# A change to a kernel

A Trainium2 kernel in raw Bass. Each change is traced through the code before it is run; then its result is given, and at the end why.

## The inputs

From the reference program:

~~~python
kernel_name = 'mk_prb_d1_jaxref_r4_2d4126'
~~~

The reference program's inputs, by name, type and shape:

~~~text
L0_attn_x: float32 [8, 512, 256]
L0_attn_W_q: float32 [256, 256]
L0_attn_b_q: float32 [256]
L0_attn_W_k: float32 [256, 256]
L0_attn_b_k: float32 [256]
L0_attn_W_v: float32 [256, 256]
L0_attn_b_v: float32 [256]
L0_attn_W_o: float32 [256, 256]
L0_attn_b_o: float32 [256]
L0_attn_rel_k_table: float32 [5, 16]
L0_attn_rel_v_table: float32 [5, 16]
L0_ffn_W_r: float32 [256, 256]
L0_ffn_W_k: float32 [256, 256]
L0_ffn_W_v: float32 [256, 256]
L0_ffn_mu_r: float32 [256]
L0_ffn_mu_k: float32 [256]
~~~

## The kernel

This version passes the check below. Parts that the changes do not touch are left out, as marked.

~~~python
from contextlib import ExitStack
import concourse.bass as bass
from concourse import mybir
F32 = mybir.dt.float32
F16 = mybir.dt.float16
ALU = mybir.AluOpType
ACT = mybir.ActivationFunctionType
P = 128
HEADS, HD = 16, 16
CH = 2
GROUP = 4
STEPS = 8
# ... lines 13 to 15 left out
M_UNIT = 64.0
MASKED = -1e30
EPS = 1e-5
# ... lines 19 to 25 stand in the diff
    [(0, 1, 0), (0, 3, 384)],
    [(1, 0, 0)],
    [(1, 1, 0), (1, 3, 384)],
    [(0, 2, 0), (1, 2, 256)],
]
# ... lines 31 to 39 stand in the diff
    ("k", 0, 1, 0, 1, [13, 15]),
    ("q", 1, 1, 1, 0, [16, 19]),
    ("heads", 3, -1, 1, 1, [21]),
# ... lines 43 to 58 stand in the diff
    ("ffn_v", 0, 1, 1, 0, [58, 59, 60, 61]),
    ("gate", 1, 1, 1, 1, [61, 62, 63, 63]),
]
BANK_OF = {(what, which): bank for what, which, _, _, bank, _ in JOBS}
class Batch:
    def __init__(self, offset, register=None):
        self.offset, self.register = offset, register
# ... lines 66 to 69 left out
    @property
    def parity(self):
# ... lines 72 to 77 stand in the diff
    def __init__(self, sem, n, first, unit=1):
        self.sem, self.n, self.first, self.unit = sem, n, first, unit
    def after(self, it, pos):
        fixed = (self.n * (it.offset - self.first[0]) + pos - self.first[1] + 1) * self.unit
        if it.register is None:
            return self.sem, max(fixed, 0)
        assert fixed > 0, "an event before the first, in the loop"
        return self.sem, it.register * (2 * self.n * self.unit) + fixed
    def happened(self, it, pos):
        return it.register is not None or (it.offset, pos) >= self.first
def rwkv_attention_block(nc, x, W_q, b_q, W_k, b_k, W_v, b_v, W_o, b_o, rel_k, rel_v, W_r, W_fk, W_fv,
                         mu_r, mu_k, out):
    BATCHES, SEQ, E = x.shape
    TB = SEQ // P
    NG = HEADS // GROUP
# ... lines 93 to 95 left out
    with ExitStack() as ctx:
        def sb(name, shape, dt=F32):
            return ctx.enter_context(nc.sbuf_tensor(name, shape, dt))
        def sem(name):
# ... lines 100 to 117 stand in the diff
        w_sum = [sb(f"w_sum{i}", [P, TB, E]) for i in range(2)]
        stats = sb("stats", [P, TB, 6])
# ... lines 120 to 122 left out
        xf = sb("xf", [P, CH, SEQ + 1])
        dx = sb("dx", [P, CH, SEQ])
        xr = sb("xr", [P, CH, SEQ])
        xk = dx
# ... lines 127 to 132 stand in the diff
        v_prev = [sb(f"v_prev{i}", [P, TB, E]) for i in range(2)]
        v_next = sb("v_next", [P, TB, E])
        ffn_act = sb("ffn_act", [P, CH, SEQ])
        gate = sb("gate", [P, TB, E])
# ... lines 137 to 142 stand in the diff
        m16 = [sb(f"m16_{g}", [P, GROUP, TB], F16) for g in range(NG)]
        mT = sb("mT", [HEADS, P], F16)
        band_arg = [sb(f"band_arg{g}", [P, 2, GROUP, TB]) for g in range(NG)]
# ... lines 146 to 154 left out
        y = sb("y", [P, TB, E])
        yT = sb("yT", [P, CH, SEQ])
        split_q = [nc.dram_tensor(f"split_q{c}", (2 * P, SEQ), F16, kind="Internal").ap() for c in range(CH)]
# ... lines 158 to 167 stand in the diff
        x_loaded = count("x_loaded", 1, (-2, 0), 16)
        ln_step = count("ln_step", 2, (-2, 0))
# ... lines 170 to 178 left out
        k_high = count("k_high", 2, (-1, 0))
        k_low = count("k_low", 2, (-1, 0))
# ... lines 181 to 187 stand in the diff
        v_shifted = count("v_shifted", 3, (-1, 0), 16)
        dx_made = count("dx_made", 2, (-1, 0))
# ... lines 190 to 192 left out
        ffn_k_taken = count("ffn_k_taken", 2, (-1, 0))
        gate_made = count("gate_made", 2, (-1, 0))
        gate_taken = count("gate_taken", 2, (-1, 0))
# ... lines 196 to 206 left out
        m_turned = count("m_turned", 4, (-1, 3))
        m_copied = count("m_copied", 4, (-1, 3))
# ... lines 209 to 216 stand in the diff
        band_values = count("band_values", 4, (0, 1))
# ... lines 218 to 222 left out
        yT_stored = count("yT_stored", 2, (1, 0))
        o_made = count("o_made", 2, (1, 0))
# ... lines 225 to 231 stand in the diff
                if n < 0:
                    n, at = n + len(JOBS), at - 1
                what, _, ahead, pos, b, _ = JOBS[n]
# ... lines 235 to 249 left out
        def max_back(n):
            back = 1
            while MAX_BANK[n - back] != MAX_BANK[n]:
                back += 1
# ... lines 254 to 269 stand in the diff
                k_src = split_k[c][half * P:(half + 1) * P, :]
                sp.wait_ge(*split_stored[c].after(it, 3))
                sp.sem_inc(sp_waited, 1)
                if it.register is not None or it.offset >= 0:
                    sp.wait_ge(*scored.after(it, 10 * g + 9))
                both = "(h r) t -> r h t"
                sp.dma_start(q_stack[g][0:32, :, :], q_src.rearrange(both, r=32)).then_inc(stack_loaded[g].sem, 16)
                sp.dma_start(k_stack[g][0:32, :, :], k_src.rearrange(both, r=32)).then_inc(stack_loaded[g].sem, 16)
                sp.dma_start(k_stack[g][32:64, :, :], k_src.rearrange(both, r=32)).then_inc(stack_loaded[g].sem, 16)
# ... lines 279 to 285 stand in the diff
                        (kh, split_k, 0, k_high), (kl, split_k, 1, k_low))):
                    if n == 0 and (it.register is not None or it.offset >= 0):
                        for g in (2 * c, 2 * c + 1):
                            sp.wait_ge(*stack_loaded[g].after(it if g == 3 else it - 1, 5))
                            sp.sem_inc(sp_waited, 1)
                    sp.wait_ge(*ready.after(it, c))
                    sp.dma_start(dst[c].rearrange("(h l e) t -> h l e t", l=2, e=HD)[:, half, :, :],
                                 src[:, c, :]).then_inc(split_stored[c].sem, 16)
            def body(it):
                nxt, late = it + 1, it - 1
                if it.real(BATCHES):
                    load_stack(late, 3)
                if has_ln(it):
                    if it.register is not None or it.offset > -2:
                        sp.wait_ge(*ln_step.after(late, 0))
                        sp.sem_inc(sp_waited, 1)
                    if it.register is not None or it.offset >= 0:
                        sp.wait_ge(*residual_copied.after(late, 1))
                    ahead = it + 2
# ... lines 305 to 310 stand in the diff
                    store_split(it, 1)
                    load_stack(it, 1)
                if late.real(BATCHES):
                    for j in range(2):
                        sp.wait_ge(*summed.after(it, j))
                        at = late.index()
                        dst = (out_rows[bass.ds(at, 1)].rearrange("o p t e -> p (o t) e")
                               if it.register is not None else out_rows[at])
                        sp.dma_start(dst[:, 2 * j:2 * j + 2, :], w_sum[late.parity][:, 2 * j:2 * j + 2, :]).then_inc(out_stored[j].sem, 16)
                if nxt.real(BATCHES):
# ... lines 321 to 324 left out
                    sp.dma_start(prev[1:113, :, :], v_next[0:112, :, :]).then_inc(v_shifted.sem, 16)
                    sp.dma_start(prev[113:128, :, :], v_next[112:127, :, :]).then_inc(v_shifted.sem, 16)
                    sp.dma_start(prev[0:1, 1:TB, :], v_next[127:128, 0:TB - 1, :]).then_inc(v_shifted.sem, 16)
                    load_stack(it, 2)
            iterations(sp, body)
            for j in range(2):
# ... lines 331 to 344 stand in the diff
            pool.wait_ge(consts_ready, 3)
# ... lines 346 to 357 stand in the diff
            nc.gpsimd.memset(band_prod[:, 1, :, 0:1], 0.0).then_inc(consts_ready, 1)
# ... lines 359 to 364 stand in the diff
                    if s == 0 and it.real(BATCHES):
                        pool.wait_ge(*gate_taken.after(it - 1, 1))
                        pool.sem_inc(pool_waited, 1)
# ... lines 368 to 416 left out
                    if s == 7 and nxt.real(BATCHES):
                        pool.wait_ge(*gate_taken.after(it, 0))
                        pool.sem_inc(pool_waited, 1)
                        g2 = gate[:, 0:2, :]
# ... lines 421 to 440 stand in the diff
                        nc.gpsimd.tensor_tensor(w, w, gate[:, 0:2, :], ALU.add).then_inc(ffn_added.sem, 1)
# ... lines 442 to 455 stand in the diff
                nc.scalar.activation(gate[:, 2 * j:2 * j + 2, :],
                                     spare[BANK_OF["gate", j]][:, :].rearrange("p (t n) -> p t n", t=2),
                                     ACT.Tanh, scale=0.5).then_inc(gate_taken.sem, 1)
            def body(it):
                nxt, late = it + 1, it - 1
                for s in range(STEPS):
                    for k in range(SLOTS):
                        n = SLOTS * s + k
                        if k == 0 and s in TAIL and (it + TAIL[s][0]).real(BATCHES):
                            at, g = it + TAIL[s][0], TAIL[s][1]
# ... lines 466 to 479 stand in the diff
                            act.wait_ge(*split_stored[c].after(late, 3))
                            nc.scalar.activation(qf[:, c, :], src[:, :], ACT.Identity, bias=cols[:, 0, c:c + 1])
                            nc.scalar.activation(qh[:, c, :], src[:, :], ACT.Identity,
                                                 bias=cols[:, 0, c:c + 1]).then_inc(q_taken.sem, 1)
                        if n in (16, 25) and nxt.real(BATCHES):
                            c = n // 25
                            act.wait_ge(*k_made.after(it, c))
                            act.wait_ge(*split_stored[c].after(late, 3))
# ... lines 488 to 515 stand in the diff
                        if n in (48, 54) and nxt.real(BATCHES):
                            c = (n - 48) // 6
                            act.wait_ge(*ffn_k_made.after(it, c))
                            act.wait_ge(*ffn_k_taken.after(late, c))
# ... lines 520 to 537 left out
                        if k in FILL_SLOT and it.real(BATCHES):
# ... lines 539 to 543 left out
                            if f == 4:
                                dst = probs[g % 2][:, i0:i0 + 2, KEY_AT[2]:KEY_AT[2] + 256]
                                src = fill_bank[b][:, :].rearrange("p (h w) -> p h w", h=2)
                            else:
                                h, j, _ = parts[0]
                                dst = probs[g % 2][:, i0 + h, KEY_AT[j]:KEY_AT[j] + 512]
                                src = fill_bank[b][:, :]
                            nc.scalar.activation(dst, src, ACT.Exp, scale=SCALE).then_inc(probs_made.sem, 1)
                if nxt.real(BATCHES):
                    take_gate(it, 1)
# ... lines 554 to 565 stand in the diff
                nc.vector.tensor_tensor(rows[0:1, 1 + n, :].rearrange(per_head, d=HD),
                                        b_k_row[:, :].rearrange(per_head, d=HD),
                                        rel_row[:, r, :].unsqueeze(1).to_broadcast([1, HEADS, HD]), ALU.add)
            nc.vector.tensor_scalar(rows[0:1, 4:6, :], mu_rows[:, :, :], -1.0, 1.0, ALU.mult,
                                    ALU.add).then_inc(rows_ready, 1)
            for r in range(3):
                nc.vector.tensor_tensor(v_bias[:, r, :].rearrange(per_head, d=HD),
# ... lines 573 to 581 stand in the diff
                dve.wait_ge(*heads_turned.after(at, g + 2))
# ... lines 583 to 638 left out
            def shift_band(it, s):
# ... lines 640 to 643 left out
                for n in range(2):
                    last = nc.vector.scalar_tensor_tensor(band_arg[g][:, n], m16[g][:, :, :], M_UNIT,
                                                          pair[:, :, n, :].rearrange("p t h -> p h t"),
                                                          ALU.mult, ALU.add)
                last.then_inc(band_shifted.sem, 1)
            def body(it):
                nxt, late = it + 1, it - 1
# ... lines 651 to 656 stand in the diff
                            (settle_max, shift_band)[k](it, s)
                        if n in (9, 62) and (it + n // 62).real(BATCHES):
                            at, j, pos = (it, 1, 0) if n == 9 else (nxt, 0, 1)
# ... lines 660 to 664 left out
                        if n in (17, 18, 19, 26, 27, 28) and nxt.real(BATCHES):
                            c, part = (n - 17) // 9, (n - 17) % 9
                            src = spare[BANK_OF["k", c]]
                            if part == 0:
                                dve.wait_ge(*k_high.after(it, c))
                                dve.wait_ge(*q_taken.after(it, c))
                                dve.wait_ge(*split_stored[c].after(late, 3))
# ... lines 672 to 678 stand in the diff
                                nc.vector.scalar_tensor_tensor(band_prod[:, 1, c, 1:SEQ], src[:, 0:SEQ - 1],
                                                               cols[:, 3, c:c + 1], qf[:, c, 1:SEQ],
                                                               ALU.add, ALU.mult).then_inc(k_taken.sem, 1)
                        if n in (11, 12, 13, 14) and nxt.real(BATCHES):
                            c = (n - 11) % 2
                            dst, row = (xr, 4) if n < 13 else (xk, 5)
# ... lines 685 to 690 left out
                        if n in (30, 31, 32, 46, 47, 48) and nxt.real(BATCHES):
                            j, r = (n - 30) // 16, (n - 30) % 16
                            src = spare[BANK_OF["v", j]][:, :].rearrange("p (t h d) -> p t h d", t=2, h=HEADS)
# ... lines 694 to 699 left out
                            dst = (v0[nxt.parity][:, ts, :, 0:HD],
                                   v_next[:, ts, :].rearrange("p t (h d) -> p t h d", d=HD),
                                   v_own[nxt.parity][:, ts, :].rearrange("p t (h d) -> p t h d", d=HD))[r]
                            bias = v_bias[:, r, :].rearrange("p (h d) -> p h d", d=HD).unsqueeze(1)
# ... lines 704 to 711 stand in the diff
                            nc.vector.tensor_tensor(w, w,
                                                    spare[BANK_OF["o", j]][:, :].rearrange("p (t n) -> p t n", t=2),
                                                    ALU.add).then_inc(summed.sem, 1)
# ... lines 715 to 717 left out
                            nc.vector.scalar_tensor_tensor(ffn_act[:, c, :], spare[BANK_OF["ffn_k", c]][:, :], 0.0,
                                                           ffn_act[:, c, :], ALU.max, ALU.mult).then_inc(ffn_k_taken.sem, 1)
                        if n in (33, 34, 36, 37) and has_ln(it):
# ... lines 721 to 723 left out
                            last = nc.vector.bn_stats(stats[:, t, :], x_nat[it.parity][:, t, :])
# ... lines 725 to 738 left out
                        if at.real(BATCHES):
                            g, i, qb = pair // 2, 2 * (pair % 2) + k // 4, TB - 1 - k % 4
                            width = P * (qb + 1)
                            dve.wait_ge(*max_scored.after(it, 8 * s + k))
                            dve.sem_inc(dve_waited, 1)
# ... lines 744 to 747 left out
            ln_aggr = count("ln_aggr", 1, (-2, 0))
# ... lines 749 to 771 stand in the diff
                token_blocks = dict(v=(w_v, xf, 1, v_made), o=(w_o, yT, 0, o_made), gate=(w_rT, xr, 0, gate_made),
                                    ffn_v=(w_fvT, ffn_act, 0, ffn_v_made))
# ... lines 774 to 804 left out
                elif what == "heads":
                    pe.wait_ge(*o_taken.after(of, which + 2))
                    for t in range(TB):
                        last = nc.tensor.transpose(dst[:, P * t:P * (t + 1)], oT[:, P * t:P * (t + 1)], ident[:, :])
# ... lines 809 to 814 left out
                elif what == "xf":
                    pe.wait_ge(*xn_made.after(late, 0))
                    for t in range(TB):
                        last = nc.tensor.transpose(dst[:, P * t:P * (t + 1)], xn[:, t, P * which:P * (which + 1)], ident[:, :])
                    last.then_inc(xn_turned.sem, 1)
                elif what == "yT":
                    pe.wait_ge(*y_made.after(late, 5))
# ... lines 822 to 839 stand in the diff
                            if pair % 2 == 0 and k == 0:
                                pe.wait_ge(*stack_loaded[g].after(at if g == 3 else at - 1, 5))
# ... lines 842 to 845 left out
                        if k in FILL_SLOT and it.real(BATCHES):
# ... lines 847 to 851 left out
                            for h, j, col in parts:
                                last = nc.tensor.matmul(fill_bank[b][:, col:col + SEQ - P * j],
                                                        k_stack[g][:, i0 + h, P * j:P * (j + 1)],
                                                        q_stack[g][:, i0 + h, P * j:SEQ], start=True, stop=True)
                            last.then_inc(scored.sem, 1)
                        at = it if s >= 2 else it - 1
                        if k in (2, 5) and at.real(BATCHES):
# ... lines 859 to 865 stand in the diff
                            for i in range(GROUP):
                                last = nc.tensor.matmul(o_bank[32 * i:32 * (i + 1), P * j:SEQ],
# ... lines 868 to 897 left out
~~~

## The check

Each version is built for the chip and then run in the instruction-level simulator with its race detector on. The run must end, and the outputs must be finite and agree with the reference within bounds. A version can fail by a data race, a semaphore race, a deadlock, NaN or inf, wrong values, a read of memory that it has not written, or a refusal by the build. The simulator fills memory that was never written with NaN and refuses most reads of bytes that still belong to an earlier tile.

## Change 1, to the kernel above

~~~diff
--- before.py
+++ after.py
@@ -19,7 +19,6 @@
 ROOT_GUESS = 0x5F3759DF
 NEWTON = 3
 KEY_AT = [768, 0, 512, 384]
-KEY_STEP = 384
 HEAD_COLS = 1280
 FILLS = [
     [(0, 0, 0)],
@@ -31,9 +30,9 @@
 FILL_SLOT = {0: 0, 1: 1, 3: 2, 4: 3, 6: 4}
 MAX_BANK = [n % 3 for n in range(STEPS * SLOTS - 1)] + [1]
 JOBS = [
-    ("heads", 2, -1, 0, 0, [1]),
-    ("xf", 0, 1, 0, 1, [3]),
-    ("xf", 1, 1, 1, 0, [4]),
+    ("xf", 0, 1, 0, 1, [0]),
+    ("xf", 1, 1, 1, 1, [3]),
+    ("heads", 2, -1, 0, 0, [4]),
     ("ffn_v", 1, 0, 0, 1, [5, 6, 7, 8]),
     ("q", 0, 1, 0, 0, [9, 11]),
     ("m", 1, 0, 0, 1, [11]),
@@ -43,16 +42,17 @@
     ("k", 1, 1, 1, 0, [22, 24]),
     ("m", 2, 0, 1, 1, [25]),
     ("v", 0, 1, 0, 1, [27, 28, 29, 29]),
-    ("band", 0, 1, 0, 0, [29]),
-    ("yT", 0, -1, 0, 0, [31]),
+    ("pairs", 0, 1, 0, 0, [29]),
+    ("band", 0, 1, 0, 0, [31]),
+    ("yT", 0, -1, 0, 1, [33]),
     ("yT", 1, -1, 1, 0, [33]),
-    ("heads", 0, 0, 2, 1, [33]),
-    ("o", 0, -1, 0, 0, [35, 36, 37, 38]),
-    ("o", 1, -1, 1, 1, [39, 40, 41, 42]),
+    ("heads", 0, 0, 2, 1, [35]),
+    ("o", 0, -1, 0, 0, [36, 37, 38, 39]),
+    ("o", 1, -1, 1, 1, [40, 41, 42, 43]),
     ("m", 3, 0, 2, 0, [41]),
     ("v", 1, 1, 1, 0, [43, 44, 45, 45]),
     ("ffn_k", 0, 1, 0, 1, [46, 47]),
-    ("heads", 1, 0, 3, 0, [49]),
+    ("heads", 1, 0, 3, 0, [50]),
     ("ffn_k", 1, 1, 1, 1, [51, 53]),
     ("gate", 0, 1, 0, 0, [52, 54, 55, 56]),
     ("m", 0, 1, 3, 1, [58]),
@@ -72,6 +72,8 @@
         return self.offset % 2
     def real(self, batches):
         return self.register is not None or 0 <= self.offset < batches
+    def is_first(self, offset):
+        return self.register is None and self.offset == offset
     def index(self):
         return self.offset if self.register is None else self.register * 2 + self.offset
 class Count:
@@ -100,18 +102,14 @@
             return ctx.enter_context(nc.semaphore(name))
         w_q, w_k, w_v, w_o = (sb(f"w_{n}", [P, CH, E]) for n in "qkvo")
         w_rT, w_fkT, w_fvT = (sb(n, [P, CH, E]) for n in ("w_rT", "w_fkT", "w_fvT"))
-        rows = sb("rows", [1, 6, E])
         rel_row = sb("rel_row", [1, 3, HD])
-        b_k_row = sb("b_k_row", [1, E])
-        mu_rows = sb("mu_rows", [1, 2, E])
         cols = sb("cols", [P, 6, CH])
         rel_v_all = sb("rel_v_all", [P, 3, HD])
-        b_v_all = sb("b_v_all", [P, E])
         b_o_all = sb("b_o_all", [P, E])
         v_bias = sb("v_bias", [P, 3, E])
         ident = sb("ident", [P, P])
         ident16 = sb("ident16", [P, P], F16)
-        head_ones = sb("head_ones", [P, 8])
+        head_ones = sb("head_ones", [P, 32])
         one = sb("one", [1, 1])
         key_mask = sb("key_mask", [P, SEQ])
         x_nat = [sb(f"x_nat{i}", [P, TB, E]) for i in range(2)]
@@ -127,6 +125,7 @@
         qf = sb("qf", [P, CH, SEQ])
         qh, ql, kh, kl = (sb(n, [P, CH, SEQ], F16) for n in ("qh", "ql", "kh", "kl"))
         band_prod = sb("band_prod", [P, 2, CH, SEQ])
+        pair_rows = sb("pair_rows", [P, SEQ])
         band = [sb(f"band{i}", [P, TB, 2, HEADS]) for i in range(2)]
         v0 = [sb(f"v0_{i}", [P, TB, HEADS, 2 * HD]) for i in range(2)]
         v_own = [sb(f"v_own{i}", [P, TB, E]) for i in range(2)]
@@ -137,6 +136,11 @@
         q_stack = [sb(f"q_stack{g}", [P, GROUP, SEQ], F16) for g in range(NG)]
         k_stack = [sb(f"k_stack{g}", [P, GROUP, SEQ], F16) for g in range(NG)]
         probs = [sb(f"probs{i}", [P, GROUP, HEAD_COLS]) for i in range(2)]
+        staging = probs[1][:, :, :].rearrange("p h n -> p (h n)")
+        rows = staging[0:1, 0:6 * E].rearrange("p (r n) -> p r n", n=E)
+        b_k_row = staging[0:1, 6 * E:7 * E]
+        mu_rows = staging[0:1, 7 * E:9 * E].rearrange("p (r n) -> p r n", n=E)
+        b_v_all = staging[:, 9 * E:10 * E]
         spill = [sb(f"spill{i}", [P, SEQ], F16) for i in range(3)]
         mx = [sb(f"mx{g}", [P, GROUP, TB]) for g in range(NG)]
         beside = sb("beside", [P, TB, HEADS])
@@ -158,10 +162,12 @@
         split_k = [nc.dram_tensor(f"split_k{c}", (2 * P, SEQ), F16, kind="Internal").ap() for c in range(CH)]
         bank = [ctx.enter_context(nc.psum_tensor(f"bank{i}", [P, 512], F32)) for i in range(8)]
         max_bank, fill_bank, o_bank, spare = bank[0:3], bank[3:5], bank[5], bank[6:8]
-        weights_in, rows_in = sem("weights_in"), sem("rows_in")
+        weights_in = [sem(f"w_{n}_in") for n in ("q", "k", "v", "o", "ffn")]
+        rows_in = sem("rows_in")
         consts_ready, vconsts_ready, turned_weights, cols_made = (
             sem(n) for n in ("consts_ready", "vconsts_ready", "turned_weights", "cols_made"))
-        setup_taken, rows_ready = sem("setup_taken"), sem("rows_ready")
+        weights_taken, cols_taken, rows_ready, zeros_ready = (
+            sem(n) for n in ("weights_taken", "cols_taken", "rows_ready", "zeros_ready"))
         pool_waited, dve_waited, sp_waited = sem("pool_waited"), sem("dve_waited"), sem("sp_waited")
         def count(name, n, first, unit=1):
             return Count(sem(name), n, first, unit)
@@ -181,7 +187,9 @@
         k_taken = count("k_taken", 2, (-1, 0))
         split_stored = [count(f"split_stored{c}", 4, (-1, 0), 16) for c in range(CH)]
         stack_loaded = [count(f"stack_loaded{g}", 6, (0 if g == 3 else -1, 0), 16) for g in range(NG)]
-        band_summed = count("band_summed", 1, (-1, 0))
+        pairs_summed = count("pairs_summed", 1, (-1, 0))
+        pairs_taken = count("pairs_taken", 1, (-1, 0))
+        band_turned = count("band_turned", 1, (-1, 0))
         band_taken = count("band_taken", 1, (-1, 0))
         v_made = count("v_made", 2, (-1, 0))
         v_stored = count("v_stored", 2, (-1, 0))
@@ -209,8 +217,7 @@
         m_row = [count(f"m_row{g}", 1, (-1 if g == 0 else 0, 0), 16) for g in range(NG)]
         scored = count("scored", 40, (0, 0))
         probs_made = count("probs_made", 40, (0, 0))
-        diagonals_masked = count("diagonals_masked", 8, (0, 0))
-        probs_masked = count("probs_masked", 8, (0, 0))
+        probs_masked = count("probs_masked", 32, (0, 0))
         o_added = count("o_added", 4, (0, 1))
         o_taken = count("o_taken", 4, (0, 2))
         band_step = count("band_step", 12, (0, 3))
@@ -225,7 +232,7 @@
         summed = count("summed", 2, (1, 0))
         out_stored = [count(f"out_stored{j}", 1, (1, 0), 16) for j in range(2)]
         last_read = dict(heads=heads_taken, ffn_v=ffn_v_taken, xf=xf_stored, q=q_taken, m=m_copied, k=k_taken,
-                         band=band_taken, yT=yT_stored, v=v_stored, o=summed, ffn_k=ffn_k_taken, gate=gate_taken)
+                         pairs=pairs_taken, band=band_taken, yT=yT_stored, v=v_stored, o=summed, ffn_k=ffn_k_taken, gate=gate_taken)
         def spare_free(job, it):
             n, at, bank = job - 1, it, JOBS[job][4]
             while True:
@@ -254,16 +261,17 @@
             return back
         SETTLE = {1: (0, 1), 3: (0, 2), 5: (0, 3), 7: (1, 0)}
         TAIL = {0: (-1, 2), 2: (-1, 3), 4: (0, 0), 6: (0, 1)}
-        TAKE = (2, 22, 34, 50)
+        TAKE = (5, 22, 36, 51)
         BAND = {1: (-1, 3), 3: (0, 0), 5: (0, 1), 7: (0, 2)}
         block = ctx.enter_context(nc.Block())
         @block.sync
         def _(sp):
-            for src, dst in ((W_q, w_q), (W_k, w_k), (W_v, w_v), (W_o, w_o)):
-                sp.dma_start(dst[:, :, :], src.rearrange("(c p) n -> p c n", p=P)).then_inc(weights_in, 16)
-            for n, src in enumerate((W_r, W_fk, W_fv)):
-                sp.dma_start(probs[0][:, n, 0:CH * E].rearrange("p (c n) -> p c n", c=CH),
-                             src.rearrange("(c p) n -> p c n", p=P)).then_inc(weights_in, 16)
+            def load_weights():
+                for n, (src, dst) in enumerate(((W_q, w_q), (W_k, w_k), (W_v, w_v), (W_o, w_o))):
+                    sp.dma_start(dst[:, :, :], src.rearrange("(c p) n -> p c n", p=P)).then_inc(weights_in[n], 16)
+                for n, src in enumerate((W_r, W_fk, W_fv)):
+                    sp.dma_start(probs[0][:, n, 0:CH * E].rearrange("p (c n) -> p c n", c=CH),
+                                 src.rearrange("(c p) n -> p c n", p=P)).then_inc(weights_in[4], 16)
             def load_stack(it, g):
                 c, half = g // 2, g % 2
                 q_src = split_q[c][half * P:(half + 1) * P, :]
@@ -279,7 +287,7 @@
                 halves = q_src.rearrange("(h l e) t -> l e h t", l=2, e=HD)
                 sp.dma_start(q_stack[g][32:48, :, :], halves[1]).then_inc(stack_loaded[g].sem, 16)
                 sp.dma_start(q_stack[g][48:64, :, :], halves[0]).then_inc(stack_loaded[g].sem, 16)
-                sp.dma_start(q_stack[g][64:65, :, :], k_stack[g][65:66, :, :]).then_inc(stack_loaded[g].sem, 16)
+                sp.dma_start(q_stack[g][64:65, :, :], q_stack[g][65:66, :, :]).then_inc(stack_loaded[g].sem, 16)
             def store_split(it, c):
                 for n, (src, dst, half, ready) in enumerate((
                         (qh, split_q, 0, q_taken), (ql, split_q, 1, q_low),
@@ -305,6 +313,10 @@
                     where = ahead.offset if it.register is None else ahead.index() % BATCHES
                     sp.dma_start(x_nat[it.parity][:, :, :], x_rows[bass.ds(where, 1)].rearrange("o p t e -> p (o t) e")
                                  if it.register is not None else x_rows[where]).then_inc(x_loaded.sem, 16)
+                if it.is_first(-2):
+                    load_weights()
+                if it.is_first(-1):
+                    sp.wait_ge(zeros_ready, NG)
                 if nxt.real(BATCHES):
                     store_split(it, 0)
                     load_stack(it, 0)
@@ -331,14 +343,6 @@
                 sp.wait_ge(*out_stored[j].after(Batch(BATCHES), 0))
         @block.gpsimd
         def _(pool):
-            for part, src in ((rows[0:1, 0, :], b_q), (b_k_row[:, :], b_k), (mu_rows[0:1, 0, :], mu_r),
-                              (mu_rows[0:1, 1, :], mu_k)):
-                pool.dma_start(part, src.rearrange("(o n) -> o n", o=1)).then_inc(rows_in, 16)
-            pool.dma_start(rel_row[:, :, :], rel_k[0:3, :].rearrange("(o r) d -> o r d", o=1)).then_inc(rows_in, 16)
-            pool.dma_start(rel_v_all[:, :, :],
-                           rel_v[0:3, :].rearrange("(o r) d -> o r d", o=1).to_broadcast([P, 3, HD])).then_inc(rows_in, 16)
-            pool.dma_start(b_v_all[:, :], b_v.rearrange("(o n) -> o n", o=1).to_broadcast([P, E])).then_inc(rows_in, 16)
-            pool.dma_start(b_o_all[:, :], b_o.rearrange("(o n) -> o n", o=1).to_broadcast([P, E])).then_inc(rows_in, 16)
             nc.gpsimd.memset(ident[:, :], 0.0).then_inc(consts_ready, 1)
             nc.gpsimd.memset(head_ones[:, :], 1.0).then_inc(consts_ready, 1)
             nc.gpsimd.memset(key_mask[:, :], 0.0).then_inc(consts_ready, 1)
@@ -346,12 +350,12 @@
             nc.gpsimd.affine_select(out=ident[:, :], in_=ident[:, :], compare_op=ALU.not_equal, fill=1.0,
                                     base=0, pattern=[[-1, P]], channel_multiplier=1).then_inc(consts_ready, 1)
             nc.gpsimd.affine_select(out=head_ones[:, :], in_=head_ones[:, :], compare_op=ALU.is_ge, fill=0.0,
-                                    base=0, pattern=[[-HD, 8]], channel_multiplier=1).then_inc(consts_ready, 1)
+                                    base=0, pattern=[[-HD, 32]], channel_multiplier=1).then_inc(consts_ready, 1)
             nc.gpsimd.affine_select(out=key_mask[:, :], in_=key_mask[:, :], compare_op=ALU.is_ge, fill=MASKED,
                                     base=SEQ - P - 2, pattern=[[-1, SEQ]], channel_multiplier=1).then_inc(consts_ready, 1)
             pool.wait_ge(consts_ready, 6)
             nc.gpsimd.affine_select(out=head_ones[:, :], in_=head_ones[:, :], compare_op=ALU.is_ge, fill=0.0,
-                                    base=HD - 1, pattern=[[HD, 8]], channel_multiplier=-1).then_inc(consts_ready, 1)
+                                    base=HD - 1, pattern=[[HD, 32]], channel_multiplier=-1).then_inc(consts_ready, 1)
             nc.gpsimd.tensor_copy(ident16[:, :], ident[:, :]).then_inc(consts_ready, 1)
             nc.gpsimd.memset(one[:, :], 1.0).then_inc(consts_ready, 1)
             nc.gpsimd.memset(xf[:, :, 0:1], 0.0).then_inc(consts_ready, 1)
@@ -359,6 +363,10 @@
             for i in range(2):
                 nc.gpsimd.memset(v_prev[i][0:1, 0, :], 0.0).then_inc(consts_ready, 1)
                 nc.gpsimd.memset(v0[i][:, :, :, HD:2 * HD], 1.0).then_inc(consts_ready, 1)
+            pool.wait_ge(consts_ready, 15)
+            for g in range(NG):
+                nc.gpsimd.memset(q_stack[g][64:128, :, :].bitcast(F32), 0.0).then_inc(zeros_ready, 1)
+            pool.wait_ge(zeros_ready, NG)
             def body(it):
                 nxt = it + 1
                 for s in range(STEPS):
@@ -421,20 +429,15 @@
                         nc.gpsimd.tensor_scalar(g2, g2, 0.5, 0.5, ALU.mult, ALU.add).then_inc(gate_ready.sem, 1)
                     if it.real(BATCHES):
                         g, i0 = s // 2, 2 * (s % 2)
-                        pool.wait_ge(*probs_made.after(it, 5 * s + 4))
-                        pool.sem_inc(pool_waited, 1)
                         pr = probs[g % 2][:, i0:i0 + 2, :]
-                        for h in range(2):
-                            part = pr[:, h, 0:3 * KEY_STEP].rearrange("p (j w) -> p j w", w=KEY_STEP)[:, :, 0:P + 1]
-                            last = nc.gpsimd.affine_select(out=part, in_=part, compare_op=ALU.is_ge, fill=0.0, base=-2,
-                                                           pattern=[[0, 3], [1, P + 1]], channel_multiplier=-1)
-                        last.then_inc(diagonals_masked.sem, 1)
-                        pool.wait_ge(*diagonals_masked.after(it, s))
-                        pool.sem_inc(pool_waited, 1)
-                        part = pr[:, :, KEY_AT[2]:KEY_AT[2] + P + 1]
-                        nc.gpsimd.affine_select(out=part, in_=part, compare_op=ALU.is_ge, fill=0.0, base=-2,
-                                                pattern=[[0, 2], [1, P + 1]],
-                                                channel_multiplier=-1).then_inc(probs_masked.sem, 1)
+                        for j, f in ((0, 2), (1, 3), (3, 3), (2, 4)):
+                            pool.wait_ge(*probs_made.after(it, 5 * s + f))
+                            pool.sem_inc(pool_waited, 1)
+                            width = P if j == TB - 1 else P + 1
+                            part = pr[:, :, KEY_AT[j]:KEY_AT[j] + width]
+                            nc.gpsimd.affine_select(out=part, in_=part, compare_op=ALU.is_ge, fill=0.0, base=-2,
+                                                    pattern=[[0, 2], [1, width]],
+                                                    channel_multiplier=-1).then_inc(probs_masked.sem, 1)
                     if s == 7 and nxt.real(BATCHES):
                         pool.wait_ge(*ffn_v_taken.after(it, 1))
                         w = w_sum[nxt.parity][:, 0:2, :]
@@ -442,14 +445,24 @@
             iterations(pool, body)
         @block.scalar
         def _(act):
-            for n, dst in enumerate((w_rT, w_fkT, w_fvT)):
-                act.wait_ge(turned_weights, n + 1)
-                nc.scalar.activation(dst[:, :, :], bank[2 + n][:, :].rearrange("p (c n) -> p c n", c=CH),
-                                     ACT.Copy).then_inc(setup_taken, 1)
-            act.wait_ge(cols_made, 1)
-            nc.scalar.activation(cols[:, :, :], o_bank[:, 0:12].rearrange("p (a c) -> p a c", c=CH),
-                                 ACT.Copy).then_inc(setup_taken, 1)
-            act.wait_ge(setup_taken, 4)
+            for part, src in ((rows[0:1, 0, :], b_q), (b_k_row[:, :], b_k), (mu_rows[0:1, 0, :], mu_r),
+                              (mu_rows[0:1, 1, :], mu_k)):
+                act.dma_start(part, src.rearrange("(o n) -> o n", o=1)).then_inc(rows_in, 16)
+            act.dma_start(rel_row[:, :, :], rel_k[0:3, :].rearrange("(o r) d -> o r d", o=1)).then_inc(rows_in, 16)
+            act.dma_start(rel_v_all[:, :, :],
+                           rel_v[0:3, :].rearrange("(o r) d -> o r d", o=1).to_broadcast([P, 3, HD])).then_inc(rows_in, 16)
+            act.dma_start(b_v_all[:, :], b_v.rearrange("(o n) -> o n", o=1).to_broadcast([P, E])).then_inc(rows_in, 16)
+            act.dma_start(b_o_all[:, :], b_o.rearrange("(o n) -> o n", o=1).to_broadcast([P, E])).then_inc(rows_in, 16)
+            def take_weights():
+                for n, dst in enumerate((w_rT, w_fkT, w_fvT)):
+                    act.wait_ge(turned_weights, n + 1)
+                    nc.scalar.activation(dst[:, :, :], bank[3 + n][:, :].rearrange("p (c n) -> p c n", c=CH),
+                                         ACT.Copy).then_inc(weights_taken, 1)
+            def take_cols():
+                act.wait_ge(cols_made, 1)
+                nc.scalar.activation(cols[:, :, :], o_bank[:, 0:12].rearrange("p (a c) -> p a c", c=CH),
+                                     ACT.Copy).then_inc(cols_taken, 1)
+                act.wait_ge(cols_taken, 1)
             def take_gate(it, j):
                 act.wait_ge(*gate_made.after(it, j))
                 act.wait_ge(*ffn_added.after(it if j else it - 1, 1 - j))
@@ -466,14 +479,28 @@
                             act.wait_ge(*o_added.after(at, g + 1))
                             act.wait_ge(*heads_turned.after(at, g + 1))
                             nc.scalar.activation(oT[:, :], o_bank[:, :], ACT.Copy).then_inc(o_taken.sem, 1)
-                        if n in (4, 5) and nxt.real(BATCHES):
-                            c = n - 4
+                        if n == 0 and it.is_first(-1):
+                            take_cols()
+                        if n == 27 and it.is_first(-1):
+                            take_weights()
+                        if n in (1, 4) and nxt.real(BATCHES):
+                            c = n // 4
                             act.wait_ge(*xn_turned.after(it, c))
                             act.wait_ge(*mixed.after(late, 3))
                             nc.scalar.activation(xf[:, c, 1:SEQ + 1], spare[BANK_OF["xf", c]][:, :],
                                                  ACT.Copy).then_inc(xf_stored.sem, 1)
-                        if n in (12, 21) and nxt.real(BATCHES):
-                            c = n // 21
+                        if s in SETTLE and n == {1: 12, 3: 26, 5: 42, 7: 59}[s] and (it + SETTLE[s][0]).real(BATCHES):
+                            at, g = it + SETTLE[s][0], SETTLE[s][1]
+                            act.wait_ge(*m_turned.after(at, g - 1))
+                            before = (at, g - 1) if g else (at - 1, 3)
+                            act.wait_ge(*m_row[before[1]].after(before[0] - (before[1] == 0), 0))
+                            nc.scalar.activation(mT[:, :], spare[BANK_OF["m", g]][0:HEADS, 0:P // 2].bitcast(F16),
+                                                 ACT.Copy).then_inc(m_copied.sem, 1)
+                            act.wait_ge(*m_copied.after(at, g - 1))
+                            act.dma_start(q_stack[g][64:65, :, :].rearrange("p h (t q) -> p (h t) q", q=P),
+                                          mT[:, :]).then_inc(m_row[g].sem, 16)
+                        if n in (12, 20) and nxt.real(BATCHES):
+                            c = n // 20
                             src = spare[BANK_OF["q", c]]
                             act.wait_ge(*q_made.after(it, c))
                             act.wait_ge(*k_taken.after(late, c))
@@ -488,28 +515,24 @@
                             nc.scalar.activation(kh[:, c, :], spare[BANK_OF["k", c]][:, :], ACT.Identity,
                                                  bias=cols[:, 1, c:c + 1]).then_inc(k_high.sem, 1)
                         if n == 30 and nxt.real(BATCHES):
-                            act.wait_ge(*band_summed.after(it, 0))
-                            nc.scalar.activation(band[nxt.parity][:, :, :, :],
-                                                 spare[BANK_OF["band", 0]][:, 0:P].rearrange("p (t a h) -> p t a h", a=2, h=HEADS),
+                            act.wait_ge(*pairs_summed.after(it, 0))
+                            act.wait_ge(*band_turned.after(late, 0))
+                            nc.scalar.activation(pair_rows[:, :], spare[BANK_OF["pairs", 0]][:, :],
+                                                 ACT.Copy).then_inc(pairs_taken.sem, 1)
+                        if n == 32 and nxt.real(BATCHES):
+                            act.wait_ge(*band_turned.after(it, 0))
+                            nc.scalar.activation(band[nxt.parity][:, :, :, :].rearrange("p t a (c h) -> p (t a c) h", h=8),
+                                                 spare[BANK_OF["band", 0]][:, :].rearrange("p (g w) -> p g w", w=32)[:, :, 0:8],
                                                  ACT.Copy).then_inc(band_taken.sem, 1)
                         if s in SETTLE and (it + SETTLE[s][0]).real(BATCHES):
                             at, g = it + SETTLE[s][0], SETTLE[s][1]
-                            if k == 2:
+                            if k == 3:
                                 act.wait_ge(*band_shifted.after(at, g - 1))
                                 act.wait_ge(*band_values.after(at - 1, g + 1))
                                 nc.scalar.activation(band_exp[g][:, :, :, :], band_arg[g][:, :, :, :], ACT.Exp,
                                                      scale=SCALE).then_inc(band_exped.sem, 1)
-                            if n == {1: 12, 3: 26, 5: 42, 7: 59}[s]:
-                                act.wait_ge(*m_turned.after(at, g - 1))
-                                before = (at, g - 1) if g else (at - 1, 3)
-                                act.wait_ge(*m_row[before[1]].after(before[0] - (before[1] == 0), 0))
-                                nc.scalar.activation(mT[:, :], spare[BANK_OF["m", g]][0:HEADS, 0:P // 2].bitcast(F16),
-                                                     ACT.Copy).then_inc(m_copied.sem, 1)
-                                act.wait_ge(*m_copied.after(at, g - 1))
-                                act.dma_start(q_stack[g][64:65, :, :].rearrange("p h (t q) -> p (h t) q", q=P),
-                                              mT[:, :]).then_inc(m_row[g].sem, 16)
-                        if n in (32, 34) and late.real(BATCHES):
-                            c = (n - 32) // 2
+                        if n in (34, 35) and late.real(BATCHES):
+                            c = n - 34
                             act.wait_ge(*y_turned.after(it, c))
                             nc.scalar.activation(yT[:, c, :], spare[BANK_OF["yT", c]][:, :],
                                                  ACT.Copy).then_inc(yT_stored.sem, 1)
@@ -554,12 +577,6 @@
             iterations(act, body)
         @block.vector
         def _(dve):
-            for g in range(NG):
-                nc.vector.memset(q_stack[g][64:128, :, :], 0.0)
-                nc.vector.memset(k_stack[g][64:128, :, :], 0.0).then_inc(vconsts_ready, 1)
-            dve.wait_ge(vconsts_ready, NG)
-            for g in range(NG):
-                nc.vector.memset(k_stack[g][64:65, :, :], M_UNIT).then_inc(vconsts_ready, 1)
             dve.wait_ge(rows_in, 8 * 16)
             per_head = "p (h d) -> p h d"
             for n, r in enumerate((0, 2, 1)):
@@ -573,9 +590,12 @@
                                         b_v_all[:, :].rearrange(per_head, d=HD),
                                         rel_v_all[:, r, :].unsqueeze(1).to_broadcast([P, HEADS, HD]),
                                         ALU.add).then_inc(vconsts_ready, 1)
-            dve.wait_ge(vconsts_ready, 2 * NG + 3)
-            dve.wait_ge(consts_ready, 15)
-            dve.wait_ge(setup_taken, 4)
+            def finish_setup():
+                for g in range(NG):
+                    nc.vector.memset(k_stack[g][64:128, :, :], M_UNIT).then_inc(vconsts_ready, 1)
+                dve.wait_ge(vconsts_ready, NG + 3)
+                dve.wait_ge(consts_ready, 15)
+                dve.wait_ge(cols_taken, 1)
             def take_heads(it, s):
                 at, g = it + TAIL[s][0], TAIL[s][1]
                 src = spare[BANK_OF["heads", g]][:, :].rearrange("p (t h d) -> p t h d", t=TB, h=GROUP)
@@ -651,6 +671,8 @@
                 for s in range(STEPS):
                     for k in range(SLOTS):
                         n = SLOTS * s + k
+                        if n == 0 and it.is_first(-1):
+                            finish_setup()
                         if n in TAKE and (it + TAIL[s][0]).real(BATCHES):
                             take_heads(it, s)
                         if s in SETTLE and k < 2 and (it + SETTLE[s][0]).real(BATCHES):
@@ -672,7 +694,7 @@
                                 nc.vector.scalar_tensor_tensor(kl[:, c, :], src[:, :], cols[:, 1, c:c + 1], kh[:, c, :],
                                                                ALU.add, ALU.subtract).then_inc(k_low.sem, 1)
                             elif part == 1:
-                                dve.wait_ge(*band_summed.after(late, 0))
+                                dve.wait_ge(*pairs_summed.after(late, 0))
                                 nc.vector.scalar_tensor_tensor(band_prod[:, 0, c, :], src[:, :], cols[:, 2, c:c + 1],
                                                                qf[:, c, :], ALU.add, ALU.mult)
                             else:
@@ -704,8 +726,8 @@
                             last = nc.vector.tensor_tensor(dst, src, bias.to_broadcast([P, 2, HEADS, HD]), ALU.add)
                             if r == 2:
                                 last.then_inc(v_stored.sem, 1)
-                        if n in (39, 43) and late.real(BATCHES):
-                            j = (n - 39) // 4
+                        if n in (40, 44) and late.real(BATCHES):
+                            j = (n - 40) // 4
                             dve.wait_ge(*o_made.after(it, j))
                             dve.wait_ge(*ffn_added.after(late, 0))
                             w = w_sum[late.parity][:, 2 * j:2 * j + 2, :]
@@ -749,23 +771,37 @@
             iterations(dve, body)
         @block.tensor
         def _(pe):
-            pe.wait_ge(weights_in, 7 * 16)
+            pe.wait_ge(rows_ready, 1)
             pe.wait_ge(consts_ready, 15)
-            for n in range(3):
-                for ci in range(CH):
-                    for di in range(CH):
-                        at = E * di + P * ci
-                        last = nc.tensor.transpose(bank[2 + n][:, E * ci + P * di:E * ci + P * (di + 1)],
-                                                   probs[0][:, n, at:at + P], ident[:, :])
-                last.then_inc(turned_weights, 1)
-            pe.wait_ge(rows_ready, 1)
             for r in range(6):
                 for c in range(CH):
                     last = nc.tensor.matmul(o_bank[:, CH * r + c:CH * r + c + 1], rows[0:1, r, P * c:P * (c + 1)],
                                             one[:, :], start=True, stop=True)
             last.then_inc(cols_made, 1)
-            pe.wait_ge(setup_taken, 4)
-            pe.wait_ge(vconsts_ready, 2 * NG)
+            def turn_weights():
+                pe.wait_ge(weights_in[4], 3 * 16)
+                pe.wait_ge(cols_taken, 1)
+                for n in range(3):
+                    for ci in range(CH):
+                        for di in range(CH):
+                            at = E * di + P * ci
+                            last = nc.tensor.transpose(bank[3 + n][:, E * ci + P * di:E * ci + P * (di + 1)],
+                                                       probs[0][:, n, at:at + P], ident[:, :])
+                    last.then_inc(turned_weights, 1)
+            def wait_for_setup(n):
+                if n == 9:
+                    pe.wait_ge(weights_in[0], 16)
+                if n == 13:
+                    pe.wait_ge(weights_in[1], 16)
+                if n == 26:
+                    turn_weights()
+                    pe.wait_ge(weights_in[2], 16)
+                    pe.wait_ge(weights_in[3], 16)
+                if n == 40:
+                    pe.wait_ge(zeros_ready, NG)
+                    pe.wait_ge(vconsts_ready, NG + 3)
+                if n == 46:
+                    pe.wait_ge(weights_taken, 3)
             def spare_work(it, job, n):
                 what, which, ahead, pos, b, parts = JOBS[job]
                 of, late, dst = it + ahead, it - 1, spare[b]
@@ -822,18 +858,24 @@
                     for t in range(TB):
                         last = nc.tensor.transpose(dst[:, P * t:P * (t + 1)], y[:, t, P * which:P * (which + 1)], ident[:, :])
                     last.then_inc(y_turned.sem, 1)
+                elif what == "pairs":
+                    pe.wait_ge(*k_taken.after(it, 1))
+                    for a in range(2):
+                        for c in range(CH):
+                            at = 32 * (2 * a + c)
+                            last = nc.tensor.matmul(dst[at:at + 32, :], head_ones[:, :], band_prod[:, a, c, :],
+                                                    start=True, stop=True, skip_group_check=True)
+                    last.then_inc(pairs_summed.sem, 1)
                 elif what == "band":
-                    pe.wait_ge(*k_taken.after(it, 1))
+                    pe.wait_ge(*pairs_taken.after(it, 0))
                     for t in range(TB):
-                        for a in range(2):
-                            for c in range(CH):
-                                at = 2 * HEADS * t + HEADS * a + 8 * c
-                                last = nc.tensor.matmul(dst[:, at:at + 8], band_prod[:, a, c, P * t:P * (t + 1)],
-                                                        head_ones[:, :], start=True, stop=True)
-                    last.then_inc(band_summed.sem, 1)
+                        last = nc.tensor.transpose(dst[:, P * t:P * (t + 1)], pair_rows[:, P * t:P * (t + 1)], ident[:, :])
+                    last.then_inc(band_turned.sem, 1)
             def body(it):
                 for s in range(STEPS):
                     for k in range(SLOTS):
+                        if it.is_first(-1):
+                            wait_for_setup(8 * s + k)
                         at, pair = max_target(it, s)
                         if at.real(BATCHES):
                             g, i, qb = pair // 2, 2 * (pair % 2) + k // 4, TB - 1 - k % 4
@@ -859,7 +901,7 @@
                             g = (s - 2) // 2 % NG
                             j = 2 * (s % 2) + (k - 2) // 3
                             if j == 0:
-                                pe.wait_ge(*probs_masked.after(at, 2 * g + 1))
+                                pe.wait_ge(*probs_masked.after(at, 8 * g + 7))
                                 pe.wait_ge(*o_taken.after(at, g + 1))
                                 if g == 0:
                                     pe.wait_ge(*v_stored.after(at - 1, 1))
~~~

### Trace

1. The hunks in order:
 - `KEY_STEP` goes. JOBS is reordered: both `xf` in spare bank 1 at slots 0 and 3, `heads 2` at 4, new `pairs` at 29, `band` at 31, `yT` at 33, with `heads` and `o` a little later.
 - `is_first` is added. The rows, `b_k_row`, `mu_rows` and `b_v_all` buffers become views of `probs[1]`. `head_ones` grows to 32 columns and `pair_rows` is new.
 - Setup semaphores are split. `band_summed` becomes `pairs_summed`, `pairs_taken` and `band_turned`. `probs_masked` counts 32.
 - SP loads weights at batch -2. The stack row 64 reset reads `q_stack` row 65.
 - Bias DMAs move from Pool to ACT. Pool zeroes `q_stack` 64:128 and masks per key block.
 - ACT gets `take_cols`, `take_weights`, a pairs copy and a band copy. DVE gets `finish_setup`. PE gets `turn_weights` and `wait_for_setup`.

2. Staging alias. The views use 10*256 = 2560 fp32 of the 4*1280 = 5120 in `probs[1]`, so they fit. The readers are DVE (bias sums) and PE (`cols` matmuls). Does ACT's first exp into `probs[1]` (batch 0, g=1) come after them? The exp follows a fill matmul. PE issued that matmul after `pe.wait_ge(vconsts_ready, NG + 3)` at slot 40 of batch -1, and `v_bias` supplies three of those increments. The `cols` matmuls are covered because ACT waits `cols_made`. Both readers are ordered.

3. `vconsts_ready`: three increments from `v_bias` and four from the `k_stack` memsets make 7, which is `NG + 3`. `consts_ready` before the loops: 3 memsets, 3 selects, then `head_ones`, `ident16`, `one`, `xf`, `band_prod` (11) and 2*2 more, giving 15. That agrees with every wait on 15.

4. Stack rows. `k_stack` 64:128 is now 64.0 everywhere. Does the old zero in rows 65 to 127 matter? The product uses `q_stack` rows 65 to 127, which Pool sets to zero and nothing printed rewrites, so those terms are 0. Row 64 gives 64*m after the `m_row` DMA and 0 after the reset. The reset reads `q_stack[g][65:66]`, zero once `sp.wait_ge(zeros_ready, NG)` passes, and that wait stands before `load_stack(it, 0)` at batch -1. The SP DMAs write k rows 0 to 63, disjoint from the DVE memset. The bitcast gives 256 fp32 words per head on an SBUF operand, a legal Pool write.

5. When does PE first read the stacks? The settle of group 0 for the next batch is at s=7, which needs pairs 0 and 1. With group 1 settled at s=1, pairs 2 and 3 fall at s=7 and s=0, so pair 0 falls at s=5, slot 40. `max_target` itself is left out. The slot-40 wait stands at the head of the slot, before the matmul.

6. Weights. `q` starts at 9, `k` at 13, `v` at 27 and `ffn_k` at 46. The waits stand at 9, 13, 26 and 46 in the same slots or before. `turn_weights` writes banks 3, 4 and 5. Bank 5 was read by `take_cols`, and `pe.wait_ge(cols_taken, 1)` closes that. Fill and `o_bank` use begins at batch 0, after `weights_taken` 3. ACT reaches `take_weights` at n=27, after `kh` at n=25 which needs PE slot 24, so no cycle forms. `probs[0]` is overwritten only after PE's later fills.

7. DVE `finish_setup` waits `cols_taken`. ACT issues `take_cols` at n=0 of batch -1, after `cols_made`, which needs only `rows_ready` from DVE's preamble. Its `rows_in` wait is the full sum of eight DMAs, 128. No circle is found.

8. Pairs matmul. The outputs start at partitions 0, 32, 64 and 96 with 512 columns, one bank. The Trainium skill's PSUM page says `first_mm` clears bits per bank and written quadrant, so four `start=True` writes in four quadrants leave one another alone. In `head_ones`, column h keeps p-16h >= 0 and 15+16h-p >= 0. Columns 8 to 31 fail the first for p <= 127 and are zero, so all 128 output rows are defined.

9. Band layout. Transposing `pair_rows` block t puts pair (a,c,h) at column 128t + 32(2a+c) + h. ACT reads group g = 4t+2a+c, words 0 to 7, and writes band `(t a c) h`, which is flat 32t+16a+8c+h. The old `at` was 32t+16a+8c. Equal, 16 groups each.

10. Band ordering. PE slot 29 waits `k_taken` 1. ACT n=30 waits `pairs_summed` and the late `band_turned`, which frees `pair_rows`. PE 31 waits `pairs_taken` and ACT 32 waits `band_turned`. DVE rewrites `band_prod` only after the late `pairs_summed`. Every edge points to an earlier slot.

11. Spare banks, middle trip.
 - Bank 1: gate 1 (ACT at iteration end), xf 0 at 0, ACT n=1, xf 1 at 3, ACT n=4, ffn_v 1 at 5 to 8. Later v 0 at 27 to 29, DVE n=32, yT 0 at 33, ACT n=34, heads 0 at 35, DVE n=36, o 1 at 40 to 43, DVE n=44, ffn_k 0 at 46.
 - Bank 0: ffn_v 0, DVE n=62, heads 2 at 4, DVE n=5, q 0 at 9. Later pairs 29, ACT 30, band 31, ACT 32, yT 1 at 33, ACT 35, o 0 at 36 to 39, DVE 40, m 3 at 41, ACT 42, v 1 at 43 to 45, DVE 48, heads 1 at 50, DVE 51, gate 0 at 52.
 - Each take follows its producer and precedes the next owner. Part of `spare_free` is left out, but its `last_read` table contains `pairs`, and positions match the counts.

12. Does ACT at n=1 overwrite `xf` while PE still reads it for `v`? ACT waits `xn_turned.after(it, 0)`, attached to PE slot 0, later than late slot 45. The TensorE page says matmuls complete in program order, so those reads are over. DVE's mixing is covered by `mixed.after(late, 3)`.

13. Masks. Fills f0 and f2 write j=0, f1 and f3 write 0:512 (j=1 and 3), f4 writes 512:768. The pairs (0,2), (1,3), (3,3), (2,4) wait on exactly those. Width 128 for j=3 covers 384:512, and 129 at 512 belongs to j=2. The regions are disjoint between selects and from ACT's concurrent writes. The old select's extra column 512 was also selected by the j=2 pass, so the results agree.

14. Mask count. Step s makes events 4s to 4s+3, so group g ends at 8g+7, which PE waits. In the loop at s=0 with the previous batch, fixed is 32 at offset 0, where the old was 8, so `after` behaves alike. Other waits on `probs_masked` in left-out lines cannot be judged.

15. ACT moves: q 1 at n=20 follows PE 19, `band_exp` at k=3 follows DVE k=1, and the m copy keeps its slot. TAKE 5, 22, 36, 51 gives s = 0, 2, 4, 6, the keys of TAIL. Heads are turned at 4, 21, 35, 50, each before its take. SBUF use falls, about 10 KiB against 2 KiB added.

16. Nothing traced fails. The riskiest new access is the setup staging in `probs[1]`, closed by PE's wait on `vconsts_ready` at slot 40. Next come the unequal mask waits, closed by `8 * g + 7`. The forecast is that the version passes, with some doubt left by unseen lines.

Verdict before the run: it passes the check (chance of passing: 82 in 100).

### Result

The version passed the check.

## Why change 1 passed

A near version failed with a data race:

~~~text
RaceCondition: Serialization hazard (Pool instruction with Q7 core 4 writing SBUF partitions 64-79 then Pool instruction with Q7 core 0 writing SBUF partitions 64-79): the earlier instruction is Pool instruction #20 and engine Pool is only synchronized with Pool instructions through #11 when the current instruction issues; two Q7 cores both reading, or both writing, the same 16 SBUF partitions at the same time can corrupt data and hang the Pool engine (seen on trn2 hardware). Make the Pool engine wait for the earlier instruction's completion before it issues the current one.
Earlier instruction:
[cut]
~~~

From that version to this one (the hunks that bear on the fault; 4 others are left out):

~~~diff
--- before.py
+++ after.py
@@ -366,6 +364,8 @@
                 nc.gpsimd.memset(v_prev[i][0:1, 0, :], 0.0).then_inc(consts_ready, 1)
                 nc.gpsimd.memset(v0[i][:, :, :, HD:2 * HD], 1.0).then_inc(consts_ready, 1)
+            pool.wait_ge(consts_ready, 15)
             for g in range(NG):
                 nc.gpsimd.memset(q_stack[g][64:128, :, :].bitcast(F32), 0.0).then_inc(zeros_ready, 1)
+            pool.wait_ge(zeros_ready, NG)
             def body(it):
                 nxt = it + 1
~~~

The easiest break is Pool's new `nc.gpsimd.memset(q_stack[g][64:128, :, :].bitcast(F32), 0.0)`. Q7 cores are counted from the operand's start partition, so core 0 writes partitions 64-79 here, while in a Pool instruction starting at partition 0 that is core 4. The GPSIMD skill page says consecutive Pool instructions are no barrier between cores. The message supplies the deciding rule: two cores both writing the same 16 partitions need a completion wait between them, even where the buffers differ.

The near version went from the constant memsets into this loop without a wait. Its message names core 4, then core 0, on 64-79, with Pool instruction #20 finished by no wait that Pool had made. The pair is likely a full-height setup write such as `v0[i][:, :, :, HD:2 * HD]`, then the first `q_stack` memset; the message is cut before it names them. `pool.wait_ge(consts_ready, 15)` covers all fifteen setup increments and keeps this right. `pool.wait_ge(zeros_ready, NG)` guards the opposite order, start 64 and then start 0; dropping it alone is not run.

In the kernel before the change DVE did these memsets, so this start-64 Pool write did not exist. The rewritten selects all start at partition 0, so core numbers agree among them; the message does not point there.

On a chip. No chip run of this version is shown, and a pass in the simulator leaves that open.

The trace in hindsight. The forecast was right. The trace never met the risk that the near version shows. Step 3 recounted the 15 increments of `consts_ready`, and step 4 called the `q_stack` memset "a legal Pool write", but neither set its start partition against the Pool writes before it. Step 16 ranked the `probs[1]` staging as riskiest and left both new Pool waits unnamed. Steps 13 and 14 recount correctly: fills 2, 3, 3 and 4, and 8g+7. Step 5 inferred `max_target`, step 11 leaned on the left-out part of `spare_free`, and step 14 on loop offsets not printed. The pass bears these out in the simulator only.

To carry over. When a memset moves to Pool and starts at a partition other than 0, renumber the Q7 cores from that start and require a completion wait or an explicit drain between it and neighbouring Pool instructions with another start that write the same partitions, before and after, even in different buffers.
